# A change to a kernel

A Trainium2 kernel in Tile for eight cores. Each change is traced through the code before it is run; then its result is given, and at the end why.

## The inputs

From the reference program:

~~~python
kernel_name = 'mk_adaln_d1_jaxref_r8_9bf67d'
~~~

The reference program's inputs, by name, type and shape, before any split over the cores:

~~~text
L0_attn_x: bfloat16 [4, 256, 256]
L0_attn_Wq: bfloat16 [256, 256]
L0_attn_bq: bfloat16 [256]
L0_attn_Wk: bfloat16 [256, 256]
L0_attn_bk: bfloat16 [256]
L0_attn_Wv: bfloat16 [256, 256]
L0_attn_bv: bfloat16 [256]
L0_attn_Wo: bfloat16 [256, 256]
L0_attn_bo: bfloat16 [256]
L0_ffn_gate_kernel: bfloat16 [256, 8]
L0_ffn_w0_kernel: bfloat16 [8, 256, 512]
L0_ffn_w1_kernel: bfloat16 [8, 256, 512]
L0_ffn_wo_kernel: bfloat16 [8, 512, 256]
L0_c: bfloat16 [4, 256]
L0_wmod: bfloat16 [256, 1536]
~~~

## The kernel

This version passes the check below.

~~~python
import concourse.bass as bass
from concourse import mybir
from concourse.libnrt import (
    PhysicalAddress,
    get_dma_mask_from_physical,
    logical_to_physical_core_id,
)
AF = mybir.ActivationFunctionType
ALU = mybir.AluOpType
AX = mybir.AxisListType
ET = mybir.EngineType
BF = mybir.dt.bfloat16
F32 = mybir.dt.float32
N_EXPERTS = 8
BANK = 2048
def input_shard_spec():
    batch = ("core_a", "core_b")
    return {"L0_attn_x": (batch, None, None), "L0_c": (batch, None)}
def kernel(tc, ins, outs):
    nc = tc.nc
    with (
        tc.sbuf_pool(name="sb", bufs=1) as sb,
        tc.psum_pool(name="ps", bufs=1) as ps,
        nc.allow_non_contiguous_dma(reason="bias and condition columns"),
        nc.allow_low_precision(reason="bf16 operands"),
    ):
        every = sb.tile([128, 8, 256], BF, name="every")
        with tc.manual_schedule(engines={ET.PE, ET.DVE, ET.Activation, ET.SP}):
            mine, spid = compute(tc, nc, sb, ps, ins, outs)
        gather(tc, nc, every, mine, spid, outs[0])
def gather(tc, nc, every, mine, spid, out):
    with tc.collective(replica_groups=[list(range(8))], shared_outs=[every[:]], sems=1) as cc:
        (recv,) = cc.sems
        for arm in tc.SwitchCoreId([ET.Pool], n=256):
            rank = arm.logical % 8
            me = int(arm) % 128
            core = lambda r: logical_to_physical_core_id(arm.logical - rank + r, arm.node_id_4, trn_type="TRN2")
            if rank == 0:
                cc.wait_entry_barrier(synchronizes=[])
                total = sum(bin(get_dma_mask_from_physical(core(r), me)).count("1") for r in range(1, 8))
                cc.wait_inc(recv, total, acquire=[every[:]])
            else:
                pa = PhysicalAddress.from_phys(core(0))
                cc.remote_dma(
                    every[:, rank, :], mine[:], remote_sem=recv, pid=pa.pnc, routing_id=pa.rid,
                    dma_engine_mask=get_dma_mask_from_physical(me, core(0)),
                )
    o_view = out.rearrange("b (h p) d -> p (b h) d", p=128)
    nc.scalar.dma_start(out=o_view[:, 0, :], in_=mine[:])
    nc.sync.dma_start(out=o_view[:, 1:8, :], in_=every[:, 1:8, :], cond=spid == 0)
def compute(tc, nc, sb, ps, ins, outs):
    pe, dve, act, pool = nc.tensor, nc.vector, nc.scalar, nc.gpsimd
    def bank(name, shape, b, dtype=F32):
        return ps.tile(shape, dtype, name=name, offset=b * BANK)
    def tile(name, shape, dtype=BF):
        return sb.tile(shape, dtype, name=name)
    x, c, wmod = ins["L0_attn_x"], ins["L0_c"], ins["L0_wmod"]
    x_sb = tile("x_sb", [128, 2, 256])
    nc.sync.dma_start(out=x_sb[:], in_=x[0].rearrange("(t p) d -> p t d", p=128))
    cT = tile("cT", [128, 2])
    act.dma_start(out=cT[:], in_=c[0].rearrange("(k p) -> p k", p=128))
    wm = tile("wm", [128, 2, 1536])
    wm_src = wmod.rearrange("(k p) n -> p k n", p=128)
    act.dma_start(out=wm[:, :, 0:512], in_=wm_src[:, :, 0:512])
    def load_w(name):
        t = tile("w" + name, [128, 2, 256])
        nc.sync.dma_start(out=t[:], in_=ins["L0_attn_W" + name].rearrange("(k p) n -> p k n", p=128))
        return t
    brow = tile("brow", [1, 3, 256])
    def load_b(i, name):
        nc.sync.dma_start(out=brow[:, i, :], in_=ins["L0_attn_b" + name][:].unsqueeze(0))
    wq = load_w("q")
    wk = load_w("k")
    load_b(0, "q")
    load_b(1, "k")
    wv = load_w("v")
    nc.sync.dma_start(out=wm[:, :, 512:1536], in_=wm_src[:, :, 512:1536])
    wo = load_w("o")
    load_b(2, "v")
    bo_bc = tile("bo_bc", [128, 256])
    nc.sync.dma_start(out=bo_bc[:], in_=ins["L0_attn_bo"][:].unsqueeze(0).broadcast_to([128, 256]))
    gate = tile("gate", [128, 2, 8])
    nc.sync.dma_start(out=gate[:], in_=ins["L0_ffn_gate_kernel"].rearrange("(k p) n -> p k n", p=128))
    spid = nc.sync.partition_id()
    x_own = tile("x_own", [128, 256])
    nc.sync.dma_start(out=x_own[:], in_=x[0, bass.ds((spid % 2) * 128, 128), :])
    w0s, w1s, wos = [], [], []
    for e in range(N_EXPERTS):
        for lst, n, k, m in ((w0s, "w0", 2, 512), (w1s, "w1", 2, 512), (wos, "wo", 4, 256)):
            t = tile(f"{n}_{e}", [128, k, m])
            nc.sync.dma_start(out=t[:], in_=ins[f"L0_ffn_{n}_kernel"][e].rearrange("(k p) n -> p k n", p=128))
            lst.append(t)
    warm = tile("warm", [128, 512])
    dve.memset(warm[:], 0.0)
    wq_pad = tile("wq_pad", [128, 2, 16, 32])
    wk_pad = tile("wk_pad", [128, 2, 16, 32])
    bpad = tile("bpad", [1, 2, 16, 32])
    mpad = tile("mpad", [128, 4, 2, 4, 32])
    v_sb = tile("v_sb", [128, 2, 16, 17])
    one = tile("one", [1, 1])
    dve.memset(one[:], 1.0)
    dve.memset(bpad[:], 0.0)
    dve.memset(bpad[:, 1, :, 16:17], 1.0)
    dve.memset(wq_pad[:], 0.0)
    dve.memset(wk_pad[:], 0.0)
    mhalf = tile("mhalf", [128, 1], F32)
    eps = tile("eps", [128, 1], F32)
    pool.memset(mhalf[:], -0.5)
    pool.memset(eps[:], 1e-5)
    ident = tile("ident", [128, 128])
    pool.memset(ident[:], 1.0)
    pool.affine_select(
        out=ident[:], in_=ident[:], compare_op=ALU.is_equal, fill=0.0, base=0,
        pattern=[[-1, 128]], channel_multiplier=1,
    )
    row0 = tile("row0", [128, 128])
    pool.memset(row0[:], 0.0)
    pool.memset(row0[0:1, :], 1.0)
    iota8 = tile("iota8", [128, 8], F32)
    for e in range(8):
        pool.memset(iota8[:, e : e + 1], float(e))
    pool.memset(mpad[:], 0.0)
    pool.memset(v_sb[:, :, :, 16:17], 1.0)
    def warm_up(b, n, cols=512):
        w_ps = bank("warm_ps", [128, 512], b)
        for _ in range(n):
            pe.matmul(w_ps[:, 0:cols], warm[:, 0:128], warm[:, 0:cols], start=True, stop=True)
    warm_up(7, 8)
    cth = tile("cth", [128, 2], F32)
    csg = tile("csg", [128, 2], F32)
    sc = tile("sc", [128, 2])
    act.activation(cth[:], cT[:], AF.Tanh, scale=0.5)
    st1 = tile("st1", [128, 2, 6], F32)
    mv1 = tile("mv1", [128, 2, 2], F32)
    ve1 = tile("ve1", [128, 2], F32)
    rs1 = tile("rs1", [128, 2], F32)
    for t in range(2):
        dve.bn_stats(st1[:, t, :], x_sb[:, t, :])
        dve.bn_aggr(mv1[:, t, :], st1[:, t, :])
        dve.tensor_scalar_add(ve1[:, t : t + 1], mv1[:, t, 1:2], 1e-5)
        pool.tensor_tensor(rs1[:, t : t + 1], ve1[:, t : t + 1], mhalf[:], op=ALU.pow)
        if t == 0:
            dve.tensor_scalar(csg[:], cth[:], 0.5, 0.5, op0=ALU.mult, op1=ALU.add)
            dve.tensor_mul(sc[:], csg[:], cT[:])
    modT_ps = bank("modT_ps", [128, 20], 0)
    def mod_cols(js):
        for j in js:
            for k in range(2):
                pe.matmul(modT_ps[:, j : j + 1], wm[:, k, j * 128 : j * 128 + 128], sc[:, k : k + 1], start=k == 0, stop=k == 1)
    mod_cols(range(4))
    modT = tile("modT", [128, 10], F32)
    xn = tile("xn", [128, 2, 256])
    for t in range(2):
        dve.tensor_scalar(xn[:, t, :], x_sb[:, t, :], mv1[:, t, 0:1], rs1[:, t : t + 1], op0=ALU.subtract, op1=ALU.mult)
    dve.tensor_copy(modT[:, 0:2], modT_ps[:, 0:2])
    dve.tensor_scalar_add(modT[:, 2:4], modT_ps[:, 2:4], 1.0)
    dve.tensor_copy(wq_pad[:, :, :, 0:16], wq[:].rearrange("p k (h j) -> p k h j", j=16))
    dve.tensor_copy(wk_pad[:, :, :, 0:16], wk[:].rearrange("p k (h j) -> p k h j", j=16))
    hT = tile("hT", [128, 2, 256])
    hT_ps = [bank(f"hT_ps{k}", [128, 256], 2 + k, BF) for k in range(2)]
    for t in range(2):
        for k in range(2):
            pe.transpose(hT_ps[k][:, t * 128 : t * 128 + 128], xn[:, t, k * 128 : k * 128 + 128], ident[:])
    warm_up(7, 1, 256)
    act.activation(hT[:, 1, :], hT_ps[1][:], AF.Identity, scale=modT[:, 3:4], bias=modT[:, 1:2])
    dve.tensor_scalar(hT[:, 0, :], hT_ps[0][:], modT[:, 2:3], modT[:, 0:1], op0=ALU.mult, op1=ALU.add)
    dve.tensor_copy(bpad[:, :, :, 0:16], brow[:, 0:2, :].rearrange("o b (h j) -> o b h j", j=16))
    for b in range(2):
        for ch in range(4):
            col = 10 + b * 4 + ch
            pe.matmul(modT_ps[:, col : col + 1], bpad[:, b, ch * 4 : ch * 4 + 4, :].rearrange("o h j -> o (h j)"), one[:], start=True, stop=True)
    bcol = tile("bcol", [128, 10], F32)
    dve.tensor_copy(bcol[:, 0:8], modT_ps[:, 10:18])
    ppid = pe.partition_id()
    own = bass.ds((ppid % 2) * 128, 128)
    q_ps = bank("q_ps", [128, 4, 128], 4)
    k_ps = bank("k_ps", [128, 4, 256], 5)
    v_ps = bank("v_ps", [128, 2, 256], 1)
    q_sb = tile("q_sb", [128, 4, 128])
    k_sb = tile("k_sb", [128, 4, 256])
    def head_cols(w, k, ch):
        return w[:, k, ch * 4 : ch * 4 + 4, :].rearrange("p h j -> p (h j)")
    for ch in range(4):
        for k in range(2):
            pe.matmul(k_ps[:, ch, :], head_cols(wk_pad, k, ch), hT[:, k, :], start=k == 0, stop=k == 1)
        for k in range(2):
            pe.matmul(q_ps[:, ch, :], head_cols(wq_pad, k, ch), hT[:, k, own], start=k == 0, stop=k == 1)
        act.activation(q_sb[:, ch, :], q_ps[:, ch, :], AF.Identity, bias=bcol[:, ch : ch + 1])
        if ch < 3:
            dve.tensor_scalar_add(k_sb[:, ch, :], k_ps[:, ch, :], bcol[:, 4 + ch : 5 + ch])
        else:
            act.activation(k_sb[:, ch, :], k_ps[:, ch, :], AF.Identity, bias=bcol[:, 4 + ch : 5 + ch])
    sc_bc = tile("sc_bc", [128, 2, 128])
    pool.tensor_copy(sc_bc[:], sc[:].unsqueeze(2).broadcast_to([128, 2, 128]))
    g_ps = bank("g_ps", [128, 2, 256], 7)
    graw = tile("graw", [128, 2, 256], F32)
    for t in range(2):
        for k in range(2):
            pe.matmul(v_ps[:, t, :], hT[:, k, t * 128 : t * 128 + 128], wv[:, k, :], start=k == 0, stop=k == 1)
    act.copy(v_sb[:, :, :, 0:16], v_ps[:].rearrange("p t (h j) -> p t h j", j=16))
    for i, j in enumerate((2, 5)):
        for k in range(2):
            pe.matmul(g_ps[:, i, :], sc_bc[:, k, :], wm[:, k, j * 256 : j * 256 + 256], start=k == 0, stop=k == 1)
    act.copy(graw[:], g_ps[:])
    mod_cols(range(6, 10))
    for k in range(2):
        pe.matmul(modT_ps[:, 18 + k : 19 + k], brow[:, 2, k * 128 : k * 128 + 128], one[:], start=True, stop=True)
    act.copy(modT[:, 6:8], modT_ps[:, 6:8])
    act.add(modT[:, 8:10], modT_ps[:, 8:10], 1.0)
    act.copy(bcol[:, 8:10], modT_ps[:, 18:20])
    gs = tile("gs", [128, 2, 256], F32)
    gt = tile("gt", [128, 2, 256], F32)
    g = tile("g", [128, 2, 256], F32)
    wo_ga = tile("wo_ga", [128, 2, 256])
    bo_ga = tile("bo_ga", [128, 256])
    w2_last = tile("w2_last", [128, 4, 256])
    for i in range(2):
        pool.tensor_scalar(gs[:, i, :], graw[:, i, :], 0.0, 0.5, op0=ALU.is_ge, op1=ALU.subtract)
        pool.tensor_mul(gt[:, i, :], graw[:, i, :], gs[:, i, :])
        pool.tensor_scalar(gt[:, i, :], gt[:, i, :], 0.125, 4.0, op0=ALU.max, op1=ALU.mult)
        pool.tensor_mul(g[:, i, :], gt[:, i, :], gs[:, i, :])
        if i == 0:
            pool.tensor_mul(wo_ga[:], wo[:], g[:, 0, :].unsqueeze(1).broadcast_to([128, 2, 256]))
            pool.tensor_mul(bo_ga[:], bo_bc[:], g[:, 0, :])
        else:
            pool.tensor_mul(w2_last[:], wos[-1][:], g[:, 1, :].unsqueeze(1).broadcast_to([128, 4, 256]))
    gb = g[:, 1, :]
    s_ps = [bank(f"s_ps{i}", [128, 2, 2, 256], 2 * i) for i in range(4)]
    for u in range(2):
        for j in range(2):
            ch = 2 * u + j
            for gr in range(4):
                r = slice(32 * gr, 32 * gr + 32)
                pe.matmul(s_ps[2 * u + gr // 2][:, gr % 2, j, :], q_sb[r, ch, :], k_sb[r, ch, :], start=True, stop=True)
    qm = tile("qm", [128, 4, 128])
    pT = tile("pT", [128, 4, 2, 2, 2, 128])
    att = tile("att", [128, 2, 128])
    attT = tile("attT", [128, 2, 128])
    rsum = tile("rsum", [128, 4, 2, 2], F32)
    def row_max(i):
        s = i % 2
        m_out = mpad[:, i, :, 2 * s : 2 * s + 2, 16].rearrange("p j g -> p g j")
        dve.tensor_reduce(m_out, s_ps[i][:], axis=AX.X, op=ALU.max, negate=True)
    def probs(i):
        u, s = i // 2, i % 2
        m_ps = bank(f"m_ps{i}", [128, 2, 128], 2 * i)
        pe.matmul(m_ps[:], ident[:], q_sb[:, 2 * u : 2 * u + 2, :], start=True, stop=False, skip_group_check=True)
        for j in range(2):
            pe.matmul(m_ps[:, j, :], mpad[:, i, j].rearrange("p h j -> p (h j)"), ident[:], start=False, stop=True, skip_group_check=True)
        half = slice(64 * s, 64 * s + 64)
        act.copy(qm[half, 2 * u : 2 * u + 2, :], m_ps[half])
        st = bank(f"st_ps{i}", [128, 2, 2, 2, 128], 2 * i)
        for j in range(2):
            ch = 2 * u + j
            for kc in range(2):
                for gg in range(2):
                    gr = 2 * s + gg
                    r = slice(32 * gr, 32 * gr + 32)
                    pe.matmul(st[:, gg, j, kc, :], k_sb[r, ch, kc * 128 : kc * 128 + 128], qm[r, ch, :], start=True, stop=True)
        act.activation(pT[:, i], st[:], AF.Exp, scale=1.0 / 16.0)
    o_ps = {}
    def weighted(i):
        u, s = i // 2, i % 2
        o_ps[i] = bank(f"o_ps{i}", [128, 2, 2, 17], 2 * i)
        for j in range(2):
            for gg in range(2):
                h = (2 * u + j) * 4 + 2 * s + gg
                for kc in range(2):
                    pe.matmul(o_ps[i][:, j, gg, :], pT[:, i, gg, j, kc, :], v_sb[:, kc, h, :], start=kc == 0, stop=kc == 1)
    def normalize(i):
        u, s = i // 2, i % 2
        dve.reciprocal(rsum[:, i], o_ps[i][:, :, :, 16])
        a = att[:, u, :].rearrange("p (j s g d) -> p j s g d", j=2, s=2, g=2)[:, :, s]
        dve.tensor_mul(a, o_ps[i][:, :, :, 0:16], rsum[:, i].unsqueeze(3).broadcast_to([128, 2, 2, 16]))
    def att_transpose(u):
        t_ps = bank(f"t_ps{u}", [128, 128], 4 * u + 1, BF)
        pe.transpose(t_ps[:], att[:, u, :], ident[:])
        dve.tensor_scalar_add(attT[:, u, :], t_ps[:], bcol[:, 8 + u : 9 + u])
    for i in range(4):
        row_max(i)
    probs(0)
    probs(1)
    weighted(0)
    normalize(0)
    probs(2)
    weighted(1)
    normalize(1)
    probs(3)
    att_transpose(0)
    x1 = bank("x1", [128, 256], 3)
    pe.matmul(x1[:], ident[:], x_own[:], start=True, stop=False)
    pe.matmul(x1[:], row0[:], bo_ga[:], start=False, stop=False)
    pe.matmul(x1[:], attT[:, 0, :], wo_ga[:, 0, :], start=False, stop=False)
    weighted(2)
    normalize(2)
    weighted(3)
    normalize(3)
    att_transpose(1)
    pe.matmul(x1[:], attT[:, 1, :], wo_ga[:, 1, :], start=False, stop=True)
    st2 = tile("st2", [128, 6], F32)
    mv2 = tile("mv2", [128, 2], F32)
    rs2 = tile("rs2", [128, 1], F32)
    dve.bn_stats(st2[:], x1[:])
    dve.bn_aggr(mv2[:], st2[:])
    act.activation(rs2[:], mv2[:, 1:2], AF.Sqrt, bias=eps[:])
    junk = tile("junk", [128, 1], F32)
    act.activation(junk[:], rs2[:], AF.Silu)
    dve.reciprocal(rs2[:], rs2[:])
    xn2 = tile("xn2", [128, 256])
    h2T = tile("h2T", [128, 2, 128])
    for k in range(2):
        dve.tensor_scalar(xn2[:, k * 128 : k * 128 + 128], x1[:, k * 128 : k * 128 + 128], mv2[:, 0:1], rs2[:], op0=ALU.subtract, op1=ALU.mult)
    for k in range(2):
        h2_ps = bank(f"h2_ps{k}", [128, 128], 2 * k, BF)
        pe.transpose(h2_ps[:], xn2[:, k * 128 : k * 128 + 128], ident[:])
        dve.tensor_scalar(h2T[:, k, :], h2_ps[:], modT[:, 8 + k : 9 + k], modT[:, 6 + k : 7 + k], op0=ALU.mult, op1=ALU.add)
    x1_sb = tile("x1_sb", [128, 256], F32)
    act.copy(x1_sb[:], x1[:])
    h_banks = ((4, 5), (6, 7), (2, 3))
    its = {}
    hs = {}
    def hidden(e):
        b0, b1 = h_banks[e % 3]
        h0 = bank(f"h0_{e}", [128, 4, 128], b0)
        h1 = bank(f"h1_{e}", [128, 4, 128], b1)
        hs[e] = h0, h1
        for h, ws in ((h0, w0s), (h1, w1s)):
            for m in range(4):
                for k in range(2):
                    pe.matmul(h[:, m, :], ws[e][:, k, m * 128 : m * 128 + 128], h2T[:, k, :], start=k == 0, stop=k == 1)
    def gated(e):
        h0, h1 = hs[e]
        s0 = tile(f"s0_{e % 3}", [128, 4, 128])
        its[e] = tile(f"it_{e % 3}", [128, 4, 128])
        act.activation(s0[:], h0[:], AF.Silu)
        dve.tensor_mul(its[e][:], s0[:], h1[:])
    acc = tile("acc", [128, 256], F32)
    cw = tile("cw", [128, 8], F32)
    mine = tile("mine", [128, 256])
    def combine(e):
        y = bank(f"y_{e}", [128, 256], e % 2)
        w2 = w2_last if e == N_EXPERTS - 1 else wos[e]
        for m in range(4):
            pe.matmul(y[:], its[e][:, m, :], w2[:, m, :], start=m == 0, stop=m == 3)
        if e == 0:
            dve.tensor_scalar_mul(acc[:], y[:], cw[:, 0:1])
        elif e < N_EXPERTS - 1:
            dve.scalar_tensor_tensor(acc[:], y[:], cw[:, e : e + 1], acc[:], op0=ALU.mult, op1=ALU.add)
        else:
            dve.scalar_tensor_tensor(mine[:], y[:], cw[:, e : e + 1], acc[:], op0=ALU.mult, op1=ALU.add)
    def routing():
        l_ps = bank("l_ps", [128, 8], 1)
        for k in range(2):
            pe.matmul(l_ps[:], h2T[:, k, :], gate[:, k, :], start=k == 0, stop=k == 1)
        lg = tile("lg", [128, 8], F32)
        top = tile("top", [128, 8], F32)
        idx = tile("idx", [128, 8], mybir.dt.uint32)
        idf = tile("idf", [128, 2], F32)
        dl = tile("dl", [128, 1], F32)
        th = tile("th", [128, 1], F32)
        w12 = tile("w12", [128, 2], F32)
        cw2 = tile("cw2", [128, 8], F32)
        dve.tensor_copy(lg[:], l_ps[:])
        dve.max(top[:], lg[:])
        dve.tensor_sub(dl[:], top[:, 0:1], top[:, 1:2])
        act.activation(th[:], dl[:], AF.Tanh, scale=0.5)
        dve.max_index(idx[:], top[:], lg[:])
        dve.tensor_copy(idf[:], idx[:, 0:2])
        dve.tensor_scalar(w12[:, 0:1], th[:], 0.5, 0.5, op0=ALU.mult, op1=ALU.add)
        dve.tensor_scalar(w12[:, 1:2], th[:], -0.5, 0.5, op0=ALU.mult, op1=ALU.add)
        dve.tensor_scalar(cw[:], iota8[:], idf[:, 0:1], w12[:, 0:1], op0=ALU.is_equal, op1=ALU.mult)
        dve.tensor_scalar(cw2[:], iota8[:], idf[:, 1:2], w12[:, 1:2], op0=ALU.is_equal, op1=ALU.mult)
        dve.tensor_add(cw[:], cw[:], cw2[:])
    hidden(0)
    routing()
    gated(0)
    hidden(1)
    gated(1)
    for e in range(2, N_EXPERTS):
        hidden(e)
        gated(e)
        combine(e - 2)
    combine(N_EXPERTS - 2)
    dve.tensor_mul(acc[:], acc[:], gb)
    dve.tensor_add(acc[:], acc[:], x1_sb[:])
    combine(N_EXPERTS - 1)
    return mine, spid
~~~

## The check

Each version is built for the chip and then run in the instruction-level simulator with its race detector on. The run must end, and the outputs must be finite and agree with the reference within bounds. A version can fail by a data race, a semaphore race, a deadlock, NaN or inf, wrong values, a read of memory that it has not written, or a refusal by the build. The simulator fills memory that was never written with NaN and refuses most reads of bytes that still belong to an earlier tile. Tile gives a tile its slot at its first write; tiles of one tag take their slots in the order in which the code first writes them, while other ready work may be reordered; a deadlock over slots is found when the kernel is built.

## Change 1, to the kernel above

~~~diff
--- before.py
+++ after.py
@@ -25,7 +25,7 @@
         nc.allow_low_precision(reason="bf16 operands"),
     ):
         every = sb.tile([128, 8, 256], BF, name="every")
-        with tc.manual_schedule(engines={ET.PE, ET.DVE, ET.Activation, ET.SP}):
+        with tc.manual_schedule(engines={ET.PE, ET.DVE, ET.Activation, ET.SP, ET.Pool}):
             mine, spid = compute(tc, nc, sb, ps, ins, outs)
         gather(tc, nc, every, mine, spid, outs[0])
 def gather(tc, nc, every, mine, spid, out):
@@ -48,6 +48,8 @@
     o_view = out.rearrange("b (h p) d -> p (b h) d", p=128)
     nc.scalar.dma_start(out=o_view[:, 0, :], in_=mine[:])
     nc.sync.dma_start(out=o_view[:, 1:8, :], in_=every[:, 1:8, :], cond=spid == 0)
+def rsqrt(pool, out, var, tmp, mhalf):
+    pool.tensor_scalar(out, var, 1e-5, -0.5, op0=ALU.add, op1=ALU.pow)
 def compute(tc, nc, sb, ps, ins, outs):
     pe, dve, act, pool = nc.tensor, nc.vector, nc.scalar, nc.gpsimd
     def bank(name, shape, b, dtype=F32):
@@ -61,177 +63,172 @@
     act.dma_start(out=cT[:], in_=c[0].rearrange("(k p) -> p k", p=128))
     wm = tile("wm", [128, 2, 1536])
     wm_src = wmod.rearrange("(k p) n -> p k n", p=128)
-    act.dma_start(out=wm[:, :, 0:512], in_=wm_src[:, :, 0:512])
+    def load_mod(lo, hi):
+        nc.sync.dma_start(out=wm[:, :, lo:hi], in_=wm_src[:, :, lo:hi])
     def load_w(name):
         t = tile("w" + name, [128, 2, 256])
         nc.sync.dma_start(out=t[:], in_=ins["L0_attn_W" + name].rearrange("(k p) n -> p k n", p=128))
         return t
-    brow = tile("brow", [1, 3, 256])
+    bpad = tile("bpad", [1, 2, 16, 32])
+    brow = tile("brow", [1, 2, 256])
+    def load_bpad(i, name):
+        nc.sync.dma_start(out=bpad[:, i, :, 0:16], in_=ins["L0_attn_b" + name].rearrange("(h j) -> h j", j=16).unsqueeze(0))
     def load_b(i, name):
         nc.sync.dma_start(out=brow[:, i, :], in_=ins["L0_attn_b" + name][:].unsqueeze(0))
-    wq = load_w("q")
-    wk = load_w("k")
-    load_b(0, "q")
-    load_b(1, "k")
-    wv = load_w("v")
-    nc.sync.dma_start(out=wm[:, :, 512:1536], in_=wm_src[:, :, 512:1536])
-    wo = load_w("o")
-    load_b(2, "v")
-    bo_bc = tile("bo_bc", [128, 256])
-    nc.sync.dma_start(out=bo_bc[:], in_=ins["L0_attn_bo"][:].unsqueeze(0).broadcast_to([128, 256]))
-    gate = tile("gate", [128, 2, 8])
-    nc.sync.dma_start(out=gate[:], in_=ins["L0_ffn_gate_kernel"].rearrange("(k p) n -> p k n", p=128))
-    spid = nc.sync.partition_id()
-    x_own = tile("x_own", [128, 256])
-    nc.sync.dma_start(out=x_own[:], in_=x[0, bass.ds((spid % 2) * 128, 128), :])
-    w0s, w1s, wos = [], [], []
-    for e in range(N_EXPERTS):
-        for lst, n, k, m in ((w0s, "w0", 2, 512), (w1s, "w1", 2, 512), (wos, "wo", 4, 256)):
-            t = tile(f"{n}_{e}", [128, k, m])
-            nc.sync.dma_start(out=t[:], in_=ins[f"L0_ffn_{n}_kernel"][e].rearrange("(k p) n -> p k n", p=128))
-            lst.append(t)
     warm = tile("warm", [128, 512])
     dve.memset(warm[:], 0.0)
     wq_pad = tile("wq_pad", [128, 2, 16, 32])
     wk_pad = tile("wk_pad", [128, 2, 16, 32])
-    bpad = tile("bpad", [1, 2, 16, 32])
     mpad = tile("mpad", [128, 4, 2, 4, 32])
     v_sb = tile("v_sb", [128, 2, 16, 17])
-    one = tile("one", [1, 1])
+    one = tile("one", [1, 128])
+    dve.memset(bpad[:, :, :, 16:32], 0.0)
+    dve.memset(bpad[:, 1, :, 16:17], 1.0)
     dve.memset(one[:], 1.0)
-    dve.memset(bpad[:], 0.0)
-    dve.memset(bpad[:, 1, :, 16:17], 1.0)
+    dve.memset(wk_pad[:], 0.0)
     dve.memset(wq_pad[:], 0.0)
-    dve.memset(wk_pad[:], 0.0)
-    mhalf = tile("mhalf", [128, 1], F32)
-    eps = tile("eps", [128, 1], F32)
+    mhalf = tile("mhalf", [128, 2], F32)
+    onef = tile("onef", [128, 1], F32)
     pool.memset(mhalf[:], -0.5)
-    pool.memset(eps[:], 1e-5)
+    pool.memset(onef[:], 1.0)
     ident = tile("ident", [128, 128])
     pool.memset(ident[:], 1.0)
     pool.affine_select(
         out=ident[:], in_=ident[:], compare_op=ALU.is_equal, fill=0.0, base=0,
         pattern=[[-1, 128]], channel_multiplier=1,
     )
-    row0 = tile("row0", [128, 128])
-    pool.memset(row0[:], 0.0)
-    pool.memset(row0[0:1, :], 1.0)
-    iota8 = tile("iota8", [128, 8], F32)
-    for e in range(8):
-        pool.memset(iota8[:, e : e + 1], float(e))
     pool.memset(mpad[:], 0.0)
     pool.memset(v_sb[:, :, :, 16:17], 1.0)
+    ppid = pe.partition_id()
+    load_mod(0, 512)
+    wk = load_w("k")
+    wq = load_w("q")
+    load_bpad(1, "k")
+    load_bpad(0, "q")
+    wv = load_w("v")
+    load_mod(512, 768)
+    wo = load_w("o")
+    load_b(0, "v")
+    load_b(1, "o")
+    load_mod(768, 1536)
+    gate = tile("gate", [128, 2, 8])
+    nc.sync.dma_start(out=gate[:], in_=ins["L0_ffn_gate_kernel"].rearrange("(k p) n -> p k n", p=128))
+    w0s, w1s, wos = ([tile(f"{n}_{e}", [128, k, m]) for e in range(N_EXPERTS)] for n, k, m in (("w0", 2, 512), ("w1", 2, 512), ("wo", 4, 256)))
+    def load_e(n, t, e):
+        nc.sync.dma_start(out=t[e][:], in_=ins[f"L0_ffn_{n}_kernel"][e].rearrange("(k p) n -> p k n", p=128))
+    for e in range(N_EXPERTS):
+        load_e("w0", w0s, e)
+        load_e("w1", w1s, e)
+        if e < N_EXPERTS - 2:
+            load_e("wo", wos, e)
+        if e in (1, 2):
+            load_e("wo", wos, N_EXPERTS - 3 + e)
+    spid = nc.sync.partition_id()
     def warm_up(b, n, cols=512):
-        w_ps = bank("warm_ps", [128, 512], b)
+        w_ps = bank(f"warm_ps{b}", [128, 512], b)
         for _ in range(n):
             pe.matmul(w_ps[:, 0:cols], warm[:, 0:128], warm[:, 0:cols], start=True, stop=True)
-    warm_up(7, 8)
+    warm_up(7, 6)
     cth = tile("cth", [128, 2], F32)
-    csg = tile("csg", [128, 2], F32)
     sc = tile("sc", [128, 2])
     act.activation(cth[:], cT[:], AF.Tanh, scale=0.5)
     st1 = tile("st1", [128, 2, 6], F32)
     mv1 = tile("mv1", [128, 2, 2], F32)
+    rs1 = tile("rs1", [128, 2], F32)
     ve1 = tile("ve1", [128, 2], F32)
-    rs1 = tile("rs1", [128, 2], F32)
     for t in range(2):
         dve.bn_stats(st1[:, t, :], x_sb[:, t, :])
+    for t in range(2):
         dve.bn_aggr(mv1[:, t, :], st1[:, t, :])
-        dve.tensor_scalar_add(ve1[:, t : t + 1], mv1[:, t, 1:2], 1e-5)
-        pool.tensor_tensor(rs1[:, t : t + 1], ve1[:, t : t + 1], mhalf[:], op=ALU.pow)
-        if t == 0:
-            dve.tensor_scalar(csg[:], cth[:], 0.5, 0.5, op0=ALU.mult, op1=ALU.add)
-            dve.tensor_mul(sc[:], csg[:], cT[:])
-    modT_ps = bank("modT_ps", [128, 20], 0)
-    def mod_cols(js):
-        for j in js:
+    rsqrt(pool, rs1[:], mv1[:, :, 1], ve1[:], mhalf[:, 0:2])
+    dve.scalar_tensor_tensor(sc[:], cth[:], 1.0, cT[:], op0=ALU.add, op1=ALU.mult)
+    xc = tile("xc", [128, 2, 256])
+    dg = tile("dg", [128, 2, 128])
+    for t in range(2):
+        dve.tensor_scalar(xc[:, t, :], x_sb[:, t, :], mv1[:, t, 0:1], None, op0=ALU.subtract)
+    for t in range(2):
+        dve.tensor_scalar(dg[:, t, :], ident[:], rs1[:, t : t + 1], None, op0=ALU.mult)
+    sc_bc = tile("sc_bc", [128, 2, 128])
+    pool.tensor_copy(sc_bc[:], sc[:].unsqueeze(2).broadcast_to([128, 2, 128]))
+    modT_ps = bank("modT_ps", [128, 14], 0)
+    def mod_cols(dst, j0, j1):
+        for j in range(j0, j1):
             for k in range(2):
-                pe.matmul(modT_ps[:, j : j + 1], wm[:, k, j * 128 : j * 128 + 128], sc[:, k : k + 1], start=k == 0, stop=k == 1)
-    mod_cols(range(4))
-    modT = tile("modT", [128, 10], F32)
-    xn = tile("xn", [128, 2, 256])
-    for t in range(2):
-        dve.tensor_scalar(xn[:, t, :], x_sb[:, t, :], mv1[:, t, 0:1], rs1[:, t : t + 1], op0=ALU.subtract, op1=ALU.mult)
-    dve.tensor_copy(modT[:, 0:2], modT_ps[:, 0:2])
-    dve.tensor_scalar_add(modT[:, 2:4], modT_ps[:, 2:4], 1.0)
+                pe.matmul(dst[:, j - j0 : j - j0 + 1], wm[:, k, j * 128 : j * 128 + 128], sc[:, k : k + 1], start=k == 0, stop=k == 1)
+    mod_cols(modT_ps, 0, 4)
+    modT = tile("modT", [128, 8], F32)
+    act.mul(modT[:, 0:2], modT_ps[:, 0:2], 0.5)
+    act.activation(modT[:, 2:4], modT_ps[:, 2:4], AF.Identity, scale=0.5, bias=onef[:])
+    dve.tensor_copy(wk_pad[:, :, :, 0:16], wk[:].rearrange("p k (h j) -> p k h j", j=16))
     dve.tensor_copy(wq_pad[:, :, :, 0:16], wq[:].rearrange("p k (h j) -> p k h j", j=16))
-    dve.tensor_copy(wk_pad[:, :, :, 0:16], wk[:].rearrange("p k (h j) -> p k h j", j=16))
+    warm_up(7, 1)
     hT = tile("hT", [128, 2, 256])
-    hT_ps = [bank(f"hT_ps{k}", [128, 256], 2 + k, BF) for k in range(2)]
-    for t in range(2):
-        for k in range(2):
-            pe.transpose(hT_ps[k][:, t * 128 : t * 128 + 128], xn[:, t, k * 128 : k * 128 + 128], ident[:])
-    warm_up(7, 1, 256)
+    hT_ps = [bank(f"hT_ps{k}", [128, 256], 2 + k) for k in range(2)]
+    for t in range(2):
+        for k in (1, 0):
+            pe.matmul(hT_ps[k][:, t * 128 : t * 128 + 128], xc[:, t, k * 128 : k * 128 + 128], dg[:, t, :], start=True, stop=True)
     act.activation(hT[:, 1, :], hT_ps[1][:], AF.Identity, scale=modT[:, 3:4], bias=modT[:, 1:2])
     dve.tensor_scalar(hT[:, 0, :], hT_ps[0][:], modT[:, 2:3], modT[:, 0:1], op0=ALU.mult, op1=ALU.add)
-    dve.tensor_copy(bpad[:, :, :, 0:16], brow[:, 0:2, :].rearrange("o b (h j) -> o b h j", j=16))
     for b in range(2):
         for ch in range(4):
-            col = 10 + b * 4 + ch
-            pe.matmul(modT_ps[:, col : col + 1], bpad[:, b, ch * 4 : ch * 4 + 4, :].rearrange("o h j -> o (h j)"), one[:], start=True, stop=True)
+            col = 4 + b * 4 + ch
+            pe.matmul(modT_ps[:, col : col + 1], bpad[:, b, ch * 4 : ch * 4 + 4, :].rearrange("o h j -> o (h j)"), one[:, 0:1], start=True, stop=True)
     bcol = tile("bcol", [128, 10], F32)
-    dve.tensor_copy(bcol[:, 0:8], modT_ps[:, 10:18])
-    ppid = pe.partition_id()
+    dve.tensor_copy(bcol[:, 0:8], modT_ps[:, 4:12])
     own = bass.ds((ppid % 2) * 128, 128)
-    q_ps = bank("q_ps", [128, 4, 128], 4)
-    k_ps = bank("k_ps", [128, 4, 256], 5)
-    v_ps = bank("v_ps", [128, 2, 256], 1)
+    q_ps = bank("q_ps", [128, 4, 128], 1)
+    k_ps = [bank(f"k_ps{ch}", [128, 256], 4 + ch) for ch in range(4)]
     q_sb = tile("q_sb", [128, 4, 128])
     k_sb = tile("k_sb", [128, 4, 256])
     def head_cols(w, k, ch):
         return w[:, k, ch * 4 : ch * 4 + 4, :].rearrange("p h j -> p (h j)")
-    for ch in range(4):
-        for k in range(2):
-            pe.matmul(k_ps[:, ch, :], head_cols(wk_pad, k, ch), hT[:, k, :], start=k == 0, stop=k == 1)
-        for k in range(2):
-            pe.matmul(q_ps[:, ch, :], head_cols(wq_pad, k, ch), hT[:, k, own], start=k == 0, stop=k == 1)
-        act.activation(q_sb[:, ch, :], q_ps[:, ch, :], AF.Identity, bias=bcol[:, ch : ch + 1])
-        if ch < 3:
-            dve.tensor_scalar_add(k_sb[:, ch, :], k_ps[:, ch, :], bcol[:, 4 + ch : 5 + ch])
-        else:
-            act.activation(k_sb[:, ch, :], k_ps[:, ch, :], AF.Identity, bias=bcol[:, 4 + ch : 5 + ch])
-    sc_bc = tile("sc_bc", [128, 2, 128])
-    pool.tensor_copy(sc_bc[:], sc[:].unsqueeze(2).broadcast_to([128, 2, 128]))
-    g_ps = bank("g_ps", [128, 2, 256], 7)
-    graw = tile("graw", [128, 2, 256], F32)
+    for u in range(2):
+        chs = (2 * u, 2 * u + 1)
+        for ch in chs:
+            for k in range(2):
+                pe.matmul(q_ps[:, ch, :], head_cols(wq_pad, k, ch), hT[:, k, own], start=k == 0, stop=k == 1)
+        for ch in chs:
+            for k in range(2):
+                pe.matmul(k_ps[ch][:], head_cols(wk_pad, k, ch), hT[:, k, :], start=k == 0, stop=k == 1)
+        for ch in chs:
+            if u == 0:
+                dve.tensor_scalar_add(k_sb[:, ch, :], k_ps[ch][:], bcol[:, 4 + ch : 5 + ch])
+            act.activation(q_sb[:, ch, :], q_ps[:, ch, :], AF.Identity, bias=bcol[:, ch : ch + 1])
+    for ch in (2, 3):
+        act.activation(k_sb[:, ch, :], k_ps[ch][:], AF.Identity, bias=bcol[:, 4 + ch : 5 + ch])
+    s_ps = [bank(f"s_ps{i}", [128, 2, 2, 256], 2 * i) for i in range(4)]
+    def scores(u):
+        for j in range(2):
+            ch = 2 * u + j
+            for gr in (0, 2, 3, 1):
+                r = slice(32 * gr, 32 * gr + 32)
+                pe.matmul(s_ps[2 * u + gr // 2][:, gr % 2, j, :], q_sb[r, ch, :], k_sb[r, ch, :], start=True, stop=True)
+    scores(0)
+    v_ps = bank("v_ps", [128, 2, 256], 4)
     for t in range(2):
         for k in range(2):
             pe.matmul(v_ps[:, t, :], hT[:, k, t * 128 : t * 128 + 128], wv[:, k, :], start=k == 0, stop=k == 1)
     act.copy(v_sb[:, :, :, 0:16], v_ps[:].rearrange("p t (h j) -> p t h j", j=16))
-    for i, j in enumerate((2, 5)):
-        for k in range(2):
-            pe.matmul(g_ps[:, i, :], sc_bc[:, k, :], wm[:, k, j * 256 : j * 256 + 256], start=k == 0, stop=k == 1)
-    act.copy(graw[:], g_ps[:])
-    mod_cols(range(6, 10))
-    for k in range(2):
-        pe.matmul(modT_ps[:, 18 + k : 19 + k], brow[:, 2, k * 128 : k * 128 + 128], one[:], start=True, stop=True)
-    act.copy(modT[:, 6:8], modT_ps[:, 6:8])
-    act.add(modT[:, 8:10], modT_ps[:, 8:10], 1.0)
-    act.copy(bcol[:, 8:10], modT_ps[:, 18:20])
+    graw = tile("graw", [128, 2, 256], F32)
     gs = tile("gs", [128, 2, 256], F32)
     gt = tile("gt", [128, 2, 256], F32)
     g = tile("g", [128, 2, 256], F32)
     wo_ga = tile("wo_ga", [128, 2, 256])
-    bo_ga = tile("bo_ga", [128, 256])
-    w2_last = tile("w2_last", [128, 4, 256])
-    for i in range(2):
+    bo_ga = tile("bo_ga", [1, 256])
+    def gate_cols(g_ps, j):
+        for k in range(2):
+            pe.matmul(g_ps, sc_bc[:, k, :], wm[:, k, j * 256 : j * 256 + 256], start=k == 0, stop=k == 1)
+    def clamp(i):
         pool.tensor_scalar(gs[:, i, :], graw[:, i, :], 0.0, 0.5, op0=ALU.is_ge, op1=ALU.subtract)
         pool.tensor_mul(gt[:, i, :], graw[:, i, :], gs[:, i, :])
         pool.tensor_scalar(gt[:, i, :], gt[:, i, :], 0.125, 4.0, op0=ALU.max, op1=ALU.mult)
         pool.tensor_mul(g[:, i, :], gt[:, i, :], gs[:, i, :])
-        if i == 0:
-            pool.tensor_mul(wo_ga[:], wo[:], g[:, 0, :].unsqueeze(1).broadcast_to([128, 2, 256]))
-            pool.tensor_mul(bo_ga[:], bo_bc[:], g[:, 0, :])
-        else:
-            pool.tensor_mul(w2_last[:], wos[-1][:], g[:, 1, :].unsqueeze(1).broadcast_to([128, 4, 256]))
-    gb = g[:, 1, :]
-    s_ps = [bank(f"s_ps{i}", [128, 2, 2, 256], 2 * i) for i in range(4)]
-    for u in range(2):
-        for j in range(2):
-            ch = 2 * u + j
-            for gr in range(4):
-                r = slice(32 * gr, 32 * gr + 32)
-                pe.matmul(s_ps[2 * u + gr // 2][:, gr % 2, j, :], q_sb[r, ch, :], k_sb[r, ch, :], start=True, stop=True)
+    ga_ps = bank("ga_ps", [128, 256], 5)
+    gate_cols(ga_ps[:], 2)
+    act.mul(graw[:, 0, :], ga_ps[:], 0.5)
+    clamp(0)
+    pool.tensor_mul(wo_ga[:], wo[:], g[:, 0, :].unsqueeze(1).broadcast_to([128, 2, 256]))
+    pool.tensor_mul(bo_ga[:], brow[:, 1, :], g[0:1, 0, :])
     qm = tile("qm", [128, 4, 128])
     pT = tile("pT", [128, 4, 2, 2, 2, 128])
     att = tile("att", [128, 2, 128])
@@ -241,7 +238,7 @@
         s = i % 2
         m_out = mpad[:, i, :, 2 * s : 2 * s + 2, 16].rearrange("p j g -> p g j")
         dve.tensor_reduce(m_out, s_ps[i][:], axis=AX.X, op=ALU.max, negate=True)
-    def probs(i):
+    def shift(i):
         u, s = i // 2, i % 2
         m_ps = bank(f"m_ps{i}", [128, 2, 128], 2 * i)
         pe.matmul(m_ps[:], ident[:], q_sb[:, 2 * u : 2 * u + 2, :], start=True, stop=False, skip_group_check=True)
@@ -249,6 +246,8 @@
             pe.matmul(m_ps[:, j, :], mpad[:, i, j].rearrange("p h j -> p (h j)"), ident[:], start=False, stop=True, skip_group_check=True)
         half = slice(64 * s, 64 * s + 64)
         act.copy(qm[half, 2 * u : 2 * u + 2, :], m_ps[half])
+    def shifted(i):
+        u, s = i // 2, i % 2
         st = bank(f"st_ps{i}", [128, 2, 2, 2, 128], 2 * i)
         for j in range(2):
             ch = 2 * u + j
@@ -257,6 +256,8 @@
                     gr = 2 * s + gg
                     r = slice(32 * gr, 32 * gr + 32)
                     pe.matmul(st[:, gg, j, kc, :], k_sb[r, ch, kc * 128 : kc * 128 + 128], qm[r, ch, :], start=True, stop=True)
+        return st
+    def probs(i, st):
         act.activation(pT[:, i], st[:], AF.Exp, scale=1.0 / 16.0)
     o_ps = {}
     def weighted(i):
@@ -273,49 +274,80 @@
         a = att[:, u, :].rearrange("p (j s g d) -> p j s g d", j=2, s=2, g=2)[:, :, s]
         dve.tensor_mul(a, o_ps[i][:, :, :, 0:16], rsum[:, i].unsqueeze(3).broadcast_to([128, 2, 2, 16]))
     def att_transpose(u):
-        t_ps = bank(f"t_ps{u}", [128, 128], 4 * u + 1, BF)
+        t_ps = bank(f"t_ps{u}", [128, 128], 4 * u, BF)
         pe.transpose(t_ps[:], att[:, u, :], ident[:])
         dve.tensor_scalar_add(attT[:, u, :], t_ps[:], bcol[:, 8 + u : 9 + u])
     for i in range(4):
         row_max(i)
-    probs(0)
-    probs(1)
+    shift(0)
+    scores(1)
+    st0 = shifted(0)
+    shift(1)
+    probs(0, st0)
+    st1_ = shifted(1)
     weighted(0)
+    late = bank("late", [128, 262], 1)
+    mod_cols(late[:, 256:260], 6, 10)
+    for k in range(2):
+        pe.matmul(late[:, 260 + k : 261 + k], brow[:, 0, k * 128 : k * 128 + 128], one[:, 0:1], start=True, stop=True)
+    gate_cols(late[:, 0:256], 5)
+    shift(2)
+    probs(1, st1_)
+    st2_ = shifted(2)
+    x1 = bank("x1", [128, 256], 3)
+    weighted(1)
+    pe.matmul(x1[:], ident[:], x_sb[:, bass.ds(ppid % 2, 1), :].rearrange("p o d -> p (o d)"), start=True, stop=False)
+    shift(3)
+    probs(2, st2_)
+    st3_ = shifted(3)
+    probs(3, st3_)
     normalize(0)
-    probs(2)
-    weighted(1)
     normalize(1)
-    probs(3)
+    dve.tensor_copy(bcol[:, 8:10], late[:, 260:262])
     att_transpose(0)
-    x1 = bank("x1", [128, 256], 3)
-    pe.matmul(x1[:], ident[:], x_own[:], start=True, stop=False)
-    pe.matmul(x1[:], row0[:], bo_ga[:], start=False, stop=False)
-    pe.matmul(x1[:], attT[:, 0, :], wo_ga[:, 0, :], start=False, stop=False)
+    dve.tensor_scalar_mul(modT[:, 4:6], late[:, 256:258], 0.5)
+    dve.tensor_scalar(modT[:, 6:8], late[:, 258:260], 0.5, 1.0, op0=ALU.mult, op1=ALU.add)
+    dve.tensor_scalar_mul(graw[:, 1, :], late[:, 0:256], 0.5)
     weighted(2)
     normalize(2)
+    pe.matmul(x1[:], one[:], bo_ga[:], start=False, stop=False)
+    pe.matmul(x1[:], attT[:, 0, :], wo_ga[:, 0, :], start=False, stop=False)
+    warm_up(5, 2)
     weighted(3)
     normalize(3)
     att_transpose(1)
     pe.matmul(x1[:], attT[:, 1, :], wo_ga[:, 1, :], start=False, stop=True)
+    clamp(1)
     st2 = tile("st2", [128, 6], F32)
     mv2 = tile("mv2", [128, 2], F32)
+    ve2 = tile("ve2", [128, 1], F32)
     rs2 = tile("rs2", [128, 1], F32)
     dve.bn_stats(st2[:], x1[:])
     dve.bn_aggr(mv2[:], st2[:])
-    act.activation(rs2[:], mv2[:, 1:2], AF.Sqrt, bias=eps[:])
+    rsqrt(pool, rs2[:], mv2[:, 1:2], ve2[:], mhalf[:, 0:1])
     junk = tile("junk", [128, 1], F32)
-    act.activation(junk[:], rs2[:], AF.Silu)
-    dve.reciprocal(rs2[:], rs2[:])
-    xn2 = tile("xn2", [128, 256])
+    act.activation(junk[:], onef[:], AF.Silu)
+    xc2 = tile("xc2", [128, 256])
+    dg2 = tile("dg2", [128, 128])
     h2T = tile("h2T", [128, 2, 128])
-    for k in range(2):
-        dve.tensor_scalar(xn2[:, k * 128 : k * 128 + 128], x1[:, k * 128 : k * 128 + 128], mv2[:, 0:1], rs2[:], op0=ALU.subtract, op1=ALU.mult)
-    for k in range(2):
-        h2_ps = bank(f"h2_ps{k}", [128, 128], 2 * k, BF)
-        pe.transpose(h2_ps[:], xn2[:, k * 128 : k * 128 + 128], ident[:])
-        dve.tensor_scalar(h2T[:, k, :], h2_ps[:], modT[:, 8 + k : 9 + k], modT[:, 6 + k : 7 + k], op0=ALU.mult, op1=ALU.add)
+    dve.tensor_scalar(xc2[:], x1[:], mv2[:, 0:1], None, op0=ALU.subtract)
+    dve.tensor_scalar(dg2[:], ident[:], rs2[:], None, op0=ALU.mult)
+    warm_up(5, 5)
+    h2_ps = [bank(f"h2_ps{k}", [128, 128], 2 * k) for k in range(2)]
+    for k in (1, 0):
+        pe.matmul(h2_ps[k][:], xc2[:, k * 128 : k * 128 + 128], dg2[:], start=True, stop=True)
+    act.activation(h2T[:, 1, :], h2_ps[1][:], AF.Identity, scale=modT[:, 7:8], bias=modT[:, 5:6])
+    dve.tensor_scalar(h2T[:, 0, :], h2_ps[0][:], modT[:, 6:7], modT[:, 4:5], op0=ALU.mult, op1=ALU.add)
     x1_sb = tile("x1_sb", [128, 256], F32)
     act.copy(x1_sb[:], x1[:])
+    gb = g[:, 1, :]
+    w2g = []
+    for e in (N_EXPERTS - 2, N_EXPERTS - 1):
+        w2g.append(tile(f"w2g_{e}", [128, 4, 256]))
+        pool.tensor_mul(w2g[-1][:], wos[e][:], gb.unsqueeze(1).broadcast_to([128, 4, 256]))
+    iota8 = tile("iota8", [128, 8], F32)
+    for e in range(8):
+        dve.memset(iota8[:, e : e + 1], float(e))
     h_banks = ((4, 5), (6, 7), (2, 3))
     its = {}
     hs = {}
@@ -339,7 +371,7 @@
     mine = tile("mine", [128, 256])
     def combine(e):
         y = bank(f"y_{e}", [128, 256], e % 2)
-        w2 = w2_last if e == N_EXPERTS - 1 else wos[e]
+        w2 = w2g[e - N_EXPERTS + 2] if e >= N_EXPERTS - 2 else wos[e]
         for m in range(4):
             pe.matmul(y[:], its[e][:, m, :], w2[:, m, :], start=m == 0, stop=m == 3)
         if e == 0:
@@ -380,8 +412,8 @@
         hidden(e)
         gated(e)
         combine(e - 2)
-    combine(N_EXPERTS - 2)
     dve.tensor_mul(acc[:], acc[:], gb)
     dve.tensor_add(acc[:], acc[:], x1_sb[:])
+    combine(N_EXPERTS - 2)
     combine(N_EXPERTS - 1)
     return mine, spid
~~~

### Trace

1. The hunks in order.
- `ET.Pool` joins `manual_schedule`.
- A helper `rsqrt` is added on Pool.
- Loads are reissued: `bpad` is filled by DMA, `brow` shrinks to [1, 2, 256], `x_own` and `bo_bc` go, and expert loads are reordered.
- LayerNorm becomes `xc` times a diagonal `dg`; `modT_ps` shrinks to 14 columns in bank 0.
- `q_ps` moves to bank 1, and `k_ps` becomes four tiles in banks 4 to 7.
- The score matmuls become `scores(u)`, with `scores(0)` called at once; `v_ps` goes to bank 4 and `ga_ps` to bank 5.
- `probs` is split into `shift`, `shifted` and `probs`, and the attention sequence is reordered with `late` in bank 1 and `x1` in bank 3.
- The second norm, `w2g`, `iota8` and the order of the last combines change.

2. Loads. Is every byte of `bpad` written before PE reads it? The DMAs fill `0:16` for i = 1 and 0, `dve.memset(bpad[:, :, :, 16:32], 0.0)` fills the rest, and index 16 of the k half becomes 1. The union is complete. Expert `wo`: e = 0..5 load their own, e = 1 also loads 8-3+1 = 6, and e = 2 also loads 7. All eight have a writer. `wm` is covered by 0:512, 512:768 and 768:1536.

3. The scale of `sc`. It is now (tanh(c/2)+1)*c, twice the old value. The readers compensate: `act.mul(modT[:, 0:2], ..., 0.5)`, `scale=0.5, bias=onef[:]`, `act.mul(graw[:, 0, :], ga_ps[:], 0.5)`, and 0.5 on each of the three `late` reads of columns made from `sc`. The values agree with the old ones.

4. First norm. `rsqrt` takes `mv1[:, :, 1]`, shape [128, 2], and writes `rs1` [128, 2] from SBUF to SBUF, so Pool touches no PSUM. The product `xc.T @ diag(rs1)` is the transposed normalized x in fp32 PSUM. `hT_ps` is [128, 256] F32, 1 KiB, within one bank. This matches the old result apart from rounding.

5. Banks up to `scores(0)`. `s_ps` has 2*2*256 = 1024 fp32 per partition, 4096 bytes, two banks: s_ps0 in 0-1, s_ps1 in 2-3, s_ps2 in 4-5, s_ps3 in 6-7. `scores(0)` writes s_ps0 and s_ps1, since `2 * u + gr // 2` gives 0 or 1. Their earlier holders are modT_ps (last read by the `bcol` copy), q_ps (read by four ACT activations) and hT_ps (read by ACT and DVE). All those reads are written earlier in the code, so the dependency tracking has them to order against. With u = 0, nothing writes s_ps2 or s_ps3 here.

6. Banks 4 to 7 after that. `v_ps` follows k_ps[0], which DVE has read; `ga_ps` follows k_ps[1], also read. k_ps[2] and k_ps[3] in banks 6 and 7 were read by ACT. At this point banks 4 to 7 last held v_ps, ga_ps, k_ps[2] and k_ps[3].

7. Row maxima. The kept lines are `for i in range(4):` / `row_max(i)`, and the new lines directly after are `shift(0)` then `scores(1)`. By hand:
- i = 0 reads `s_ps[0]`, written by `scores(0)`.
- i = 1 reads `s_ps[1]`, likewise.
- i = 2 runs `dve.tensor_reduce(m_out, s_ps[2][:], ...)`. Which line wrote s_ps[2]? The only writer is `pe.matmul(s_ps[2 * u + gr // 2]...` with u = 1, reached through `scores(1)`, which comes later.
- i = 3 reads `s_ps[3]` in the same state.

In the old code the score loop `for u in range(2)` ran whole before the four maxima. Splitting it has moved the writer of two tiles behind their reader.

8. Can the schedule repair that order? Dependencies are taken from the traced accesses, so a read traced before the write becomes a write-after-read edge: PE's `scores(1)` is held until DVE has read. DVE is in `manual_schedule`, so row_max(2) also keeps its place ahead of everything DVE does later. No increment tied to the score data precedes this read. The tile has not had its first write either, so it does not yet own its slot; the bytes at banks 4 to 7 belong to v_ps, ga_ps, k_ps[2] and k_ps[3]. The finding is a read of a tile that nothing has written, over bytes of earlier tiles, on every schedule.

9. Does the fault show as wrong values instead? Even if such a read were let through, `mpad` for i = 2 and 3 would hold maxima of unrelated data. But the check refuses such a read of bytes that still belong to an earlier tile and marks unwritten memory as NaN, so the read itself is met first. Could it be a deadlock? row_max(2) depends on no later PE result, since its writer comes after it; a cycle would need the read to wait for that write, and the traced order points the other way. The builder's handling of a read before the first write is not printed.

10. Remaining attention banks. st_ps0 covers banks 0-1 and is read by Exp in `probs(0, st0)` before o_ps0 (bank 0) and `late` (bank 1, 262*4 = 1048 bytes). st_ps1 in 2-3 is read by `probs(1, st1_)` before `x1` in bank 3 and o_ps1 in bank 2. `t_ps0` takes bank 0 after normalize(0), and t_ps1 takes bank 4 after normalize(2). `warm_up(5, 2)` follows Exp of st_ps2. These orders hold.

11. `late` and `x1`. The matmuls in `late` use disjoint columns and each group finishes before the next starts, so a bank-wide clear of written bits cannot hurt a pending group. `x1` opens with `start=True`, and no other group uses bank 3 until it stops. `one[:]` [1, 128] against `bo_ga` [1, 256] is a K = 1 matmul adding the bias to every row, which replaces `row0`.

12. Tail. `w2g` index e-6 gives 0 and 1. `acc` is scaled by `gb` after combine(5), then combines 6 and 7 add already gated products. `h_banks` (2, 3) reuses x1's bank after `act.copy(x1_sb[:], x1[:])`. `l_ps` takes bank 1 after DVE's reads of `late`. No fault appears here.

13. Weighing. One fault is certain on every schedule: row_max(2) and row_max(3) read s_ps[2] and s_ps[3] ahead of their only writer, `scores(1)`. Everything else traced closes. The forecast is a failure as a read of unwritten memory or another tile's data; a builder stop under another name is the smaller possibility.

Verdict before the run: it reads memory that it has not written, or goes out of bounds (chance of passing: 4 in 100).

### Result

The version was refused by the build.

~~~text
AssertionError: tensor_scalar on nc.gpsimd: op0=add and op1=pow must each be one of bypass, add, subtract, mult, max, min, is_equal, is_gt, is_ge, is_le, is_lt, the Pool engine's TENSOR_SCALAR op set (neuron-cc: NCC_IXCG966 "Instruction engine check failed (Pool)"; a bit-vector op pair is a Vector-engine-only form there, NCC_IBIR766). not_equal and the bit-vector ops run on nc.vector.tensor_scalar; divide, pow, mod and abs_max on neither engine's tensor_scalar
~~~

## Trying a fix

The message refuses a tensor_scalar on nc.gpsimd with op0=add and op1=pow: pow is outside Pool's listed tensor_scalar ops, and on neither engine's. Only the added helper `rsqrt` issues that pair; both its calls hit it, leaving `tmp` and `mhalf` unused. Trace step 4 checked only its memories and shapes. The repair must add 1e-5, then raise to -0.5 by an accepted instruction: the Pool `tensor_tensor` with `ALU.pow` that the passing kernel ran. `ve1`, `ve2` and `mhalf` already have matching shapes; mending the helper cures both calls. Separately, step 7's fault stands behind this refusal: `row_max(2)` and `row_max(3)` precede `scores(1)`, the only writer of `s_ps[2]` and `s_ps[3]`. They must follow it, while maxima 0 and 1 stay ahead of `shift(0)`, whose bank they release.

~~~diff
--- before.py
+++ after.py
@@ -50,5 +50,6 @@
     nc.sync.dma_start(out=o_view[:, 1:8, :], in_=every[:, 1:8, :], cond=spid == 0)
 def rsqrt(pool, out, var, tmp, mhalf):
-    pool.tensor_scalar(out, var, 1e-5, -0.5, op0=ALU.add, op1=ALU.pow)
+    pool.tensor_scalar_add(tmp, var, 1e-5)
+    pool.tensor_tensor(out, tmp, mhalf, op=ALU.pow)
 def compute(tc, nc, sb, ps, ins, outs):
     pe, dve, act, pool = nc.tensor, nc.vector, nc.scalar, nc.gpsimd
@@ -278,8 +279,10 @@
         pe.transpose(t_ps[:], att[:, u, :], ident[:])
         dve.tensor_scalar_add(attT[:, u, :], t_ps[:], bcol[:, 8 + u : 9 + u])
-    for i in range(4):
+    for i in range(2):
         row_max(i)
     shift(0)
     scores(1)
+    for i in range(2, 4):
+        row_max(i)
     st0 = shifted(0)
     shift(1)
~~~

The power now uses the instruction that passed before, with shapes [128, 2] and [128, 1] on all operands. The four maxima each follow their score writer and precede their `shift`; DVE has no earlier work that waits on them, so no cycle appears. No tile or bank is added. The risks are the Pool form of `tensor_scalar_add`, which is not printed elsewhere, and a further fault behind the refusal. Both look small, so a pass is likely. Chance of passing: 83 in 100.

The patched version passed the check.

The pass confirms that the build accepts a Pool `tensor_scalar_add` followed by the `pow`. It does not prove the second hunk, which no run tested alone; no chip ran it. The patch cures the refusal and gives up the fused instruction. The add could also go on DVE, as before the change. The text before the patch says of maxima 0 and 1 "whose bank they release"; `m_ps0` lies in bank 0, which only maximum 0 reads, and maximum 1 reads banks 2 and 3.

## Why change 1 failed

An op that is legal in one Pool instruction is not thereby legal in another: each op of a Pool `tensor_scalar` is checked against that instruction's own set, and the rule comes from the message. Before the change the first norm was protected by its split, a DVE add into `ve1` and a Pool `tensor_tensor` against `mhalf`; the second used an ACT `Sqrt` and a DVE `reciprocal`.

On a chip. The build refuses this version, so no program exists and nothing reaches a chip.

The trace in hindsight. Step 4 missed the fault. It checked the shapes and memory of `rsqrt` and did not ask whether `ALU.pow` was legal in a Pool `tensor_scalar`. The rule's full list comes from the message, but the printed code gave a warning: the passing kernel never put pow in a `tensor_scalar`, and the new helper left two of its parameters unused. Step 13's "Everything else traced closes" fails with it. No step examined the second call, on `rs2`, so step 12's "No fault appears here" holds only for the lines that it names.

Steps 7 and 8 rightly placed the reads of `s_ps[2]` and `s_ps[3]` before their only writer in the code. The patched version orders them the other way, but no run shows how the check would have named that fault. The ranking was false: the build refused `ALU.pow` in a Pool `tensor_scalar` before any simulated read. "On every schedule" in steps 8 and 13 holds only for a program that gets built.

To carry over. When a change puts a `tensor_scalar` on Pool or alters its ops, check each op against that instruction's own op set on that engine; pow accepted in a Pool `tensor_tensor` does not make it legal there. Rank a build refusal ahead of any fault that needs a run.
